# A change to a kernel

A Trainium2 kernel in Tile. Each change is traced through the code before it is run; then its result is given, and at the end why.

## The inputs

The reference program's inputs, by name, type and shape:

~~~text
x: float32 [4, 1024, 512]
cond_1024: float32 [4, 512]
mask_BxS_bf1: bool [4, 1024]
L0_cond_torus_dist: float32 [1, 1024, 1024]
L0_cond_ln1_g: float32 [512]
L0_cond_ln1_b: float32 [512]
L0_cond_Wqkv: float32 [512, 1536]
L0_cond_Wout: float32 [512, 512]
L0_cond_torus_scale: float32 [16]
L0_cond_ln2_g: float32 [512]
L0_cond_ln2_b: float32 [512]
L0_cond_W1: float32 [512, 2048]
L0_cond_b1: float32 [2048]
L0_cond_W2: float32 [2048, 512]
L0_cond_b2: float32 [512]
L0_cond_Wt: float32 [512, 1024]
L0_cond_bt: float32 [1024]
L1_cond_g1: float32 [512]
L1_cond_w_ada1: float32 [1024, 512]
L1_cond_b_ada1: float32 [1024]
L1_cond_w_qkv: float32 [1536, 512]
L1_cond_b_qkv: float32 [1536]
L1_cond_w_proj: float32 [512, 512]
L1_cond_b_proj: float32 [512]
L1_cond_g2: float32 [512]
L1_cond_w_ada2: float32 [1024, 512]
L1_cond_b_ada2: float32 [1024]
L1_cond_w_fc1: float32 [2048, 512]
L1_cond_b_fc1: float32 [2048]
L1_cond_w_fc2: float32 [512, 2048]
L1_cond_b_fc2: float32 [512]
~~~

## The kernel

This version passes the check below. Parts that the changes do not touch are left out, as marked.

~~~python
from contextlib import ExitStack
import concourse.bass as bass
import concourse.tile as tile
from concourse import mybir
from concourse._compat import with_exitstack
from concourse.masks import make_identity
F32 = mybir.dt.float32
BF16 = mybir.dt.bfloat16
U8 = mybir.dt.uint8
AF = mybir.ActivationFunctionType
ALU = mybir.AluOpType
AX = mybir.AxisListType
PSUM = bass.MemoryType.PSUM
DRAM = bass.MemoryType.DRAM
P = 128
B, L, D, H, F = 4, 1024, 512, 16, 2048
HD = D // H
KT = D // P
FT = F // P
LT = L // P
NT = B * LT
NHG = D // P
HPG = H // NHG
QC = 256
NQ = QC // P
EPS = 1e-5
RMS_EPS = 1e-6
FMAX = 3.0e38
BIG = 1e30
MAGIC = 12582912.0
SCALE = float(HD) ** -0.5
ALL = {
# ... lines 33 to 35 left out
def two_blocks(ctx: ExitStack, tc: tile.TileContext, a: dict, out: bass.AP):
    nc = tc.nc
    const = ctx.enter_context(tc.tile_pool(name="const", bufs=1))
    dram = ctx.enter_context(tc.tile_pool(name="dram", bufs=1, space=DRAM))
    def column(name, n):
        t = const.tile([P, n], F32, name=f"col_{name}")
        nc.scalar.dma_start(t, a[name].rearrange("(t p) -> p t", p=P))
        return t
    def row(pool, name, parts=P):
        v = a[name]
        t = pool.tile([parts, v.shape[0]], F32, name=f"row_{name}")
        nc.scalar.dma_start(t, v.partition_broadcast(parts))
        return t
    ident = const.tile([P, P], F32, name="ident")
    make_identity(nc, ident)
    identb = const.tile([P, P], BF16, name="identb")
    nc.vector.tensor_copy(identb, ident)
    ones = const.tile([P, P], F32, name="ones")
    nc.gpsimd.memset(ones, 1.0)
    onesb = const.tile([P, P], BF16, name="onesb")
    nc.gpsimd.memset(onesb, 1.0)
    eps_ln = const.tile([P, 1], F32, name="eps_ln")
    nc.gpsimd.memset(eps_ln, EPS)
    eps_rms = const.tile([P, 1], F32, name="eps_rms")
    nc.gpsimd.memset(eps_rms, RMS_EPS)
    g1c, b1c = column("L0_cond_ln1_g", KT), column("L0_cond_ln1_b", KT)
    g2c, b2c = column("L0_cond_ln2_g", KT), column("L0_cond_ln2_b", KT)
    btc = column("L0_cond_bt", 2 * KT)
    bf1c = column("L0_cond_b1", FT)
    tscale = row(const, "L0_cond_torus_scale")
    mod_a = const.tile([P, KT, B], F32, name="mod_a")
    mod_b = const.tile([P, KT, B], F32, name="mod_b")
    ada_rows = {
        n: [dram.tile([2, D], F32, name=f"ada{n}_{b}") for b in range(B)] for n in (1, 2)
    }
    squares = const.tile([P, NT], F32, name="squares")
    wf1 = dram.tile([P, KT, F], BF16, name="wf1_q")
    wf2 = dram.tile([P, FT, D], BF16, name="wf2_q")
    x1, x2, x3 = (
        [dram.tile([P, D], F32, name=f"x{n}_{t}") for t in range(NT)] for n in (1, 2, 3)
    )
    def copy(i, o, x):
        if i % 2:
            nc.vector.tensor_copy(o, x)
        else:
            nc.scalar.copy(o, x)
    def norm_stats(small, xs):
        n = len(xs)
        mv = small.tile([P, n, 2], F32, name="mv")
        for i, x in enumerate(xs):
            st = small.tile([P, 6], F32, name="bnst")
            nc.vector.bn_stats(st, x)
            nc.vector.bn_aggr(mv[:, i, :], st)
        rstd = small.tile([P, n], F32, name="rstd")
        nc.scalar.activation(rstd, mv[:, :, 1], AF.Sqrt, bias=eps_ln)
        nc.vector.reciprocal(rstd, rstd)
        return mv, rstd
    def quantise(small, src, dst, wmean, deq):
        am = small.tile([src.shape[0], 1], F32, name="am")
        nc.vector.tensor_reduce(am, src, AX.X, ALU.max, apply_absolute_value=True)
        s = factors(small, am, wmean, deq)
        nc.vector.tensor_scalar(src, src, s, MAGIC, ALU.mult, ALU.add)
        nc.gpsimd.tensor_scalar(dst, src, 1.0, -MAGIC, ALU.mult, ALU.add)
    def factors(small, am, wmean, deq):
        n = am.shape[0]
        nc.vector.tensor_scalar(am, am, EPS, 1.0 / 127.0, ALU.max, ALU.mult)
        s = small.tile([n, 1], F32, name="qs")
        nc.vector.reciprocal(s, am)
        nc.vector.tensor_scalar_mul(deq, am, wmean[:n])
        return s
    def ternary(stage, small, psum, mean, src, dst):
        shape = list(src[0].shape)
        size = shape[1] * shape[2]
        def load(view):
            w = stage.tile([P, F], F32, name="wpiece")[:, :size]
            nc.sync.dma_start(w.rearrange("p (m n) -> p m n", m=shape[1]), view)
            return w
        part = small.tile([P, len(src)], F32, name="part", tag="part")
# ... lines 114 to 122 left out
        tot = psum.tile([P, len(src)], F32, name="tot", tag="mm")
# ... lines 124 to 126 left out
        s = small.tile([P, 1], F32, name="ws", tag="ws")
        nc.vector.reciprocal(s, mean)
        w = load(src[0])
        for t in range(len(src)):
# ... lines 131 to 134 left out
            if isinstance(dst[t], tuple):
                q = stage.tile([P, F], BF16, name="wpiece_q", bufs=1)[:, :size]
# ... lines 137 to 144 left out
    def attention(pools, parts, softmax, clean, masked, pieces, early):
        small, pts, ots, op, ps_s, ps_mm, ps_acc = pools
        begin, half, exp = softmax
        stats, prep, qkv, project = parts
        heads, sums, pt, es, lows, o_tiles, mask, accs = {}, {}, {}, {}, {}, {}, {}, {}
        def start(u, j):
            es[u, j] = begin(u[0], u[1], u[2] * NQ + u[3], j)
        def scores(u, c):
            b, hg, qc, qi = u
            qt = qc * NQ + qi
            if c == 0:
                if qi == 0:
                    sums[b, hg, qc] = small.tile([P, NQ, HPG], F32, name="sums")
                lows[u] = small.tile([P, HPG, 2], F32, name="low")
            qT, kT, _ = heads[b, hg]
            s = [ps_s.tile([P, 512], F32, name="scores", tag="s") for _ in range(HPG)]
# ... lines 161 to 175 left out
        def weigh(u, j):
            exp(es[u, j], lows[u][:, j, 1:2], sums[u[:3]][:, u[3], j : j + 1])
        def turn(u, j, h2, engine):
            b, hg, qc, qi = u
            if qi == 0:
                pt[b, hg, qc, j, h2] = pts.tile([P, LT // 2, QC], F32, name="pt", tag=f"pt{h2}")
            tr = ps_mm.tile([P, LT // 2, P], F32, name="tr", tag="mm")
            for k in range(LT // 2):
                nc.tensor.transpose(
                    tr[:, k, :], es[u, j][:, bass.ts(h2 * (LT // 2) + k, P)], ident
                )
            engine(pt[b, hg, qc, j, h2][:, :, bass.ts(qi, P)], tr)
        def product(pair, k):
            b, hg, qc = pair
            if k == 0:
                accs[pair] = ps_acc.tile([P, 2, QC], F32, name="acc", tag="acc")
            acc, v = accs[pair][:, 0, :], heads[b, hg][2]
            for j in range(HPG):
                nc.tensor.matmul(
                    acc[j * HD : (j + 1) * HD, :],
                    lhsT=v[:, k, j * HD : (j + 1) * HD],
                    rhs=pt[b, hg, qc, j, k // (LT // 2)][:, k % (LT // 2), :],
                    start=(k == 0), stop=(k == LT - 1),
                )
        def take(pair):
            o_t = ots.tile([P, QC], F32, name="o_t")
            clean(o_t, accs[pair][:, 0, :])
            r = sums.pop(pair)
            nc.vector.reciprocal(r, r)
            nc.vector.tensor_scalar_max(r, r, 0.0)
            return pair, o_t, r
        def back(pair, o_t, r):
            b, hg, qc = pair
            tr = accs.pop(pair)[:, 1, :].rearrange("p (n q) -> p n q", n=NQ)
            for q in range(NQ):
                nc.tensor.transpose(tr[:, q, :], o_t[:, bass.ts(q, P)], ident)
            for q in range(NQ):
                if hg == 0:
                    o_tiles[b, qc * NQ + q] = op.tile([P, D], F32, name="o")
                nc.vector.tensor_tensor(
                    o_tiles[b, qc * NQ + q][:, bass.ts(hg, P)].rearrange(
                        "p (j d) -> p j d", j=HPG
                    ),
                    tr[:, q, :].rearrange("p (j d) -> p j d", j=HPG),
                    r[:, q, :].unsqueeze(2).to_broadcast([P, HPG, HD]),
                    ALU.mult,
                )
        units = [
# ... lines 224 to 230 left out
        SL = 8
        n_stats, n_prep, n_qkv, n_proj = pieces
        plan = {}
        def spread(gen, n, first, last):
            slots = [s for s in range(first, last) if s % SL > 5 or (s % 4 and s // SL % 2 == 0)]
            for p in range(n):
                plan.setdefault(slots[p * len(slots) // n], []).append((gen, 1))
            plan.setdefault(last - 1, []).append((gen, 1000))
        def in_turn(*gens):
            gens = list(gens)
            while gens:
                gen = gens.pop(0)
                for free in gen:
                    yield free
                    if free:
                        gens.append(gen)
                        break
        for b in range(B):
            first = b * NHG * nu
            if b:
                at = first - nu
                spread(stats(b), n_stats, SL * (at - 2 * nu), SL * (at - nu if early else at))
                spread(prep(b), n_prep, SL * (at - nu if early else at), SL * (at + 4))
                spread(qkv(b, 0, heads), n_qkv, SL * (at + 4), SL * first)
            for hg in range(1, NHG):
                at = first + (hg - 1) * nu
                gen = qkv(b, hg, heads)
                if b and hg == 1:
                    both = in_turn(project(b - 1, o_tiles), gen)
                    spread(both, n_proj + n_qkv, SL * (at + 2) + 2, SL * (at + nu))
                else:
                    spread(gen, n_qkv, SL * (at + 1), SL * (at + nu))
        end = len(units)
        spread(project(B - 1, o_tiles), n_proj, SL * (end + 2) + 2, SL * (end + nu))
        for gen in (stats(0), prep(0), qkv(0, 0, heads)):
            for _ in gen:
                pass
        mask[0] = masked(0)
        for j in range(HPG):
            start(units[0], j)
        ready = None
        with tc.manual_schedule(engines=ALL):
            for i in range(end + nu):
                now = units[i] if i < end else None
                old = units[i - 1] if 0 < i <= end else None
                pair = units[i - 3][:3] if i % 2 and 3 <= i < end + 3 else None
                for c in range(2):
                    if now:
                        scores(now, c)
                    if c:
                        groups = (2, 0), (3, 0), (2, 1), (3, 1)
                        exps = [(now, 0), (now, 1)] if now else []
                        steps = (), (4, 5, 6, 7), (), ()
                    else:
                        groups = (0, 0), (0, 1), (1, 0), (1, 1)
                        exps = [(old, 2), (old, 3)] if old else []
                        steps = (), (0, 1, 2, 3), (), ()
                    for k in range(4):
# ... lines 289 to 301 left out
                        elif ready and k == 0:
                            back(*ready)
                            ready = None
                        for gen, n in plan.get(SL * i + 4 * c + k, ()):
                            for _ in range(n):
                                if next(gen, None) is None:
                                    break
                    if i + 1 < end:
                        after = units[i + 1]
                        if c == 0 and after[0] not in mask:
                            mask[after[0]] = masked(after[0])
                        for j in (0, 1) if c == 0 else (2, 3):
                            start(after, j)
    def exponentials(e, low, total):
        nc.scalar.activation(e, e, AF.Exp, bias=low, scale=-1.0, accum_out=total)
    with ExitStack() as st:
        wp = st.enter_context(tc.tile_pool(name="l0w", bufs=1))
        wqkv = wp.tile([P, KT, 3 * D], F32, name="wqkv")
        wout = wp.tile([P, KT, D], F32, name="wout")
        xp = st.enter_context(tc.tile_pool(name="l0x", bufs=5))
        def load_x(b, t):
            x = xp.tile([P, D], F32, name="x_in")
            nc.sync.dma_start(x, a["x"][b, bass.ts(t, P), :])
            return x
        with tc.tile_pool(name="mod", bufs=1) as ap, tc.tile_pool(
            name="mod_ps", bufs=1, space=PSUM
        ) as ps:
            gT = ap.tile([P, KT, B], F32, name="gT")
            nc.sync.dma_start(gT, a["condT"].rearrange("(t p) b -> p t b", p=P))
            wt = ap.tile([P, KT, 2 * D], F32, name="wt")
            nc.sync.dma_start(wt, a["L0_cond_Wt"].rearrange("(t p) n -> p t n", p=P))
            nc.scalar.activation(gT, gT, AF.Gelu_apprx_tanh)
            tp_ps = ps.tile([P, 2 * KT, B], F32, name="tp_ps", tag="mm")
            for m in range(2 * KT):
                for k in range(KT):
                    nc.tensor.matmul(
                        tp_ps[:, m, :],
                        lhsT=wt[:, k, bass.ts(m, P)],
                        rhs=gT[:, k, :],
                        start=(k == 0),
                        stop=(k == KT - 1),
                    )
            tp = ap.tile([P, 2 * KT, B], F32, name="tp")
            nc.vector.tensor_tensor(
                tp, tp_ps, btc.unsqueeze(2).to_broadcast([P, 2 * KT, B]), ALU.add
            )
            for o, v in ((mod_a, g1c), (mod_b, b1c)):
                nc.vector.scalar_tensor_tensor(
                    o, tp[:, :KT, :], 1.0, v.unsqueeze(2).to_broadcast([P, KT, B]),
                    ALU.add, ALU.mult,
                )
            nc.vector.tensor_tensor(mod_b, mod_b, tp[:, KT:, :], ALU.add)
        for k in range(KT):
            nc.sync.dma_start(wqkv[:, k, :], a["L0_cond_Wqkv"][bass.ts(k, P), :])
        nc.sync.dma_start(wout, a["L0_cond_Wout"].rearrange("(t p) n -> p t n", p=P))
        tmp = st.enter_context(tc.tile_pool(name="l0t", bufs=2))
        hp = st.enter_context(tc.tile_pool(name="l0h", bufs=1))
        qkvp = st.enter_context(tc.tile_pool(name="l0qkv", bufs=2))
        dp = st.enter_context(tc.tile_pool(name="l0d", bufs=2))
        sp = st.enter_context(tc.tile_pool(name="l0s", bufs=9))
        pts = st.enter_context(tc.tile_pool(name="l0pt", bufs=6))
        op = st.enter_context(tc.tile_pool(name="l0o", bufs=LT))
        small = st.enter_context(tc.tile_pool(name="l0small", bufs=4))
        ps_s = st.enter_context(tc.tile_pool(name="l0ps_s", bufs=4, space=PSUM))
        ps_mm = st.enter_context(tc.tile_pool(name="l0ps_mm", bufs=3, space=PSUM))
        ps_acc = st.enter_context(tc.tile_pool(name="l0ps_acc", bufs=1, space=PSUM))
        hT, rows = {}, {}
        def masked(b):
            m8 = tmp.tile([P, L], U8, name="m8", bufs=1)
            nc.sync.dma_start(m8, a["mask"][b].partition_broadcast(P))
            m = tmp.tile([P, L], BF16, name="maskb")
            nc.gpsimd.tensor_scalar(m, m8, -BIG, BIG, ALU.mult, ALU.add)
            return m
        def stats(b):
            mv = small.tile([P, LT, 2], F32, name="mv")
            for t in range(LT):
                st = small.tile([P, 6], F32, name="bnst")
                nc.vector.bn_stats(st, load_x(b, t))
                nc.vector.bn_aggr(mv[:, t, :], st)
                yield True
            rstd = small.tile([P, LT], F32, name="rstd")
            nc.scalar.activation(rstd, mv[:, :, 1], AF.Sqrt, bias=eps_ln)
            nc.vector.reciprocal(rstd, rstd)
            rows[b] = mv, rstd
            yield True
        def prep(b):
            mv, rstd = rows.pop(b)
            hT[b] = hp.tile([P, KT, L], F32, name="hT")
            xs = []
            for t in range(LT):
                x = load_x(b, t)
                nc.vector.tensor_scalar(
                    x, x, mv[:, t, 0:1], rstd[:, t : t + 1], ALU.subtract, ALU.mult
                )
                xs.append(x)
                yield True
                if t % 4 < 3:
                    continue
                yield True
                yield True
                for k in range(KT):
                    tr = ps_mm.tile([P, 4, P], F32, name="tr_x", tag="mm")
                    for i in range(4):
                        nc.tensor.transpose(tr[:, i, :], xs[i][:, bass.ts(k, P)], ident)
                    nc.scalar.activation(
                        hT[b][:, k, bass.ts(t // 4, 512)],
                        tr.rearrange("p t q -> p (t q)"),
                        AF.Identity,
                        scale=mod_a[:, k, b : b + 1],
                        bias=mod_b[:, k, b : b + 1],
                    )
                    yield True
                xs = []
        def qkv(b, hg, heads):
            qT = qkvp.tile([P, L], F32, name="qT")
            kT = qkvp.tile([P, L], F32, name="kT")
            v = qkvp.tile([P, LT, P], F32, name="v")
            heads[b, hg] = qT, kT, v
            for half in range(2):
                for n, o in ((0, qT), (1, kT)):
                    mm = ps_mm.tile([P, 512], F32, name="qk_ps", tag="mm")
                    for k in range(KT):
                        nc.tensor.matmul(
                            mm,
                            lhsT=wqkv[:, k, bass.ds(n * D + hg * P, P)],
                            rhs=hT[b][:, k, bass.ts(half, 512)],
                            start=(k == 0),
                            stop=(k == KT - 1),
                        )
                        if k < KT - 1:
                            yield False
                    if n == 0:
                        nc.scalar.mul(o[:, bass.ts(half, 512)], mm, -SCALE)
                    else:
                        nc.vector.tensor_copy(o[:, bass.ts(half, 512)], mm)
                    yield True
                mm = ps_mm.tile([P, 4, P], F32, name="v_ps", tag="mm")
                for i in range(4):
                    for k in range(KT):
                        nc.tensor.matmul(
                            mm[:, i, :],
                            lhsT=hT[b][:, k, bass.ts(half * 4 + i, P)],
                            rhs=wqkv[:, k, bass.ds(2 * D + hg * P, P)],
                            start=(k == 0),
                            stop=(k == KT - 1),
                        )
                    if i < 3:
                        yield False
                nc.scalar.copy(v[:, half * 4 : half * 4 + 4, :], mm)
                yield True
        dists = {}
        def begin(b, hg, qt, j):
            if j == 0:
                dists[qt] = dp.tile([P, L], F32, name="dist")
                nc.sync.dma_start(dists[qt], a["L0_cond_torus_dist"][0, bass.ts(qt, P), :])
            h = hg * HPG + j
            e = sp.tile([P, L], F32, name="e")
            nc.gpsimd.tensor_scalar(
                e, dists[qt], tscale[:, h : h + 1], 1.0, ALU.mult, ALU.mult
            )
            return e
        def half_l0(e, low, c, s):
            e = e[:, bass.ts(c, 512)]
            nc.vector.tensor_tensor_reduce(
                out=e, in0=s, in1=e, op0=ALU.add, op1=ALU.min, scale=1.0,
                scalar=low[:, 0:1] if c else 3.0e38, accum_out=low[:, c : c + 1],
            )
        def clean(o, x):
            nc.vector.tensor_scalar(o, x, -FMAX, FMAX, ALU.max, ALU.min)
        def project(b, o_tiles):
            def turned(t):
                o = o_tiles.pop((b, t))
                tr = ps_mm.tile([P, KT, P], F32, name="tr_ot", tag="mm")
                for k in range(KT):
                    nc.tensor.transpose(tr[:, k, :], o[:, bass.ts(k, P)], ident)
                oT = tmp.tile([P, KT, P], F32, name="oT")
                copy(t, oT, tr)
                return oT
            oT = turned(0)
            yield True
            for t in range(LT):
                x = load_x(b, t)
                after = turned(t + 1) if t + 1 < LT else None
                yield True
                mm = ps_mm.tile([P, D], F32, name="out_ps", tag="mm")
                for k in range(KT):
                    nc.tensor.matmul(
                        mm, lhsT=oT[:, k, :], rhs=wout[:, k, :],
                        start=(k == 0), stop=(k == KT - 1),
                    )
                    if k == 1:
                        yield False
                nc.vector.tensor_tensor(x, mm, x, ALU.add)
                nc.sync.dma_start(x1[b * LT + t], x)
                oT = after
                yield True
        attention(
            (small, pts, tmp, op, ps_s, ps_mm, ps_acc), (stats, prep, qkv, project),
            (begin, half_l0, exponentials), clean, masked,
            (LT + 1, LT + 2 * KT + 4, 24, 1 + 3 * LT), early=False,
        )
    w1p = ctx.enter_context(tc.tile_pool(name="l1w", bufs=1))
    wq1 = w1p.tile([P, KT, NHG, 3 * P], BF16, name="wq1")
    wp1 = w1p.tile([P, KT, D], BF16, name="wp1")
    mv2 = w1p.tile([P, NT, 2], F32, name="mv2")
    rms2 = w1p.tile([P, NT], F32, name="rms2")
    means = {n: w1p.tile([P, 1], F32, name=f"mean_{n}") for n in ("q", "p", "a1", "a2", 1, 2)}
    xqT, deqs = {}, {}
    def modulate(pool, x, rstd, rows):
        xn = pool.tile([P, D], F32, name="xn")
        nc.vector.scalar_tensor_tensor(xn, x, rstd, rows[:, 0, :], ALU.mult, ALU.mult)
        nc.gpsimd.tensor_tensor(xn, xn, rows[:, 1, :], ALU.add)
        return xn
    def ada_load(pool, n, b):
        t = pool.tile([P, 2, D], F32, name="ada")
        for i in range(2):
            nc.sync.dma_start(t[:, i, :], ada_rows[n][b][i].partition_broadcast(P))
        return t
    def row_scale(b, n):
        at = slice(b * LT, (b + n) * LT)
        mean, r = mv2[:, at, 0], rms2[:, at]
        nc.vector.tensor_tensor(r, mean, mean, ALU.mult)
        nc.vector.tensor_tensor(r, r, mv2[:, at, 1], ALU.add)
        nc.scalar.activation(r, r, AF.Sqrt, bias=eps_rms)
        nc.vector.reciprocal(r, r)
    def turn_bf16(psum, q, dst):
        tr = psum.tile([P, KT, P], BF16, name="tr_q", tag="mm")
        for k in range(KT):
            nc.tensor.transpose(tr[:, k, :], q[:, bass.ts(k, P)], identb)
        nc.scalar.copy(dst, tr)
    def quantised_input(b, pools):
        adap, xp, tmp, small, psum, home = pools
        rows = ada_load(adap, 1, b)
        xqT[b] = home.tile([P, KT, L], BF16, name="xqT")
        deqs[b] = w1p.tile([P, LT], F32, name="deqs", bufs=2)
        xns, xqs = {}, {}
        for t in range(LT + 4):
            if t < LT:
                at = b * LT + t
                x = xp.tile([P, D], F32, name="xr")
                nc.sync.dma_start(x, x2[at])
                xns[t] = modulate(tmp, x, rms2[:, at : at + 1], rows)
            if 0 <= t - 2 < LT:
                xqs[t - 2] = tmp.tile([P, D], BF16, name="xq")
# ... lines 546 to 551 left out
    TB = 4
    with ExitStack() as st:
        wp = st.enter_context(tc.tile_pool(name="f0w", bufs=1))
        w1 = wp.tile([P, KT, F], F32, name="w1")
        w2 = wp.tile([P, FT, D], F32, name="w2")
        hp = st.enter_context(tc.tile_pool(name="f0h", bufs=2))
        xp = st.enter_context(tc.tile_pool(name="f0x", bufs=2 * TB))
        xin = st.enter_context(tc.tile_pool(name="f0xin", bufs=2))
        tmp = st.enter_context(tc.tile_pool(name="f0t", bufs=3))
        stage = st.enter_context(tc.tile_pool(name="f0st", bufs=2))
        adap = st.enter_context(tc.tile_pool(name="f0ada", bufs=1))
        small = st.enter_context(tc.tile_pool(name="f0small", bufs=2))
        ps_mm = st.enter_context(tc.tile_pool(name="f0ps", bufs=4, space=PSUM))
        ps_acc = st.enter_context(tc.tile_pool(name="f0ps_acc", bufs=1, space=PSUM))
        b2r = row(wp, "L0_cond_b2")
        def groups(name, m):
            view = a[name].rearrange("(t p) n -> p t n", p=P)
            return [view[:, bass.ts(t, m), :] for t in range(view.shape[1] // m)]
        def modulation(n, cqT, c_deq):
            wb = adap.tile([P, KT, 2 * D], BF16, name="wada")
# ... lines 572 to 577 left out
            deq = adap.tile([B, 1], F32, name="deq_a")
            nc.vector.tensor_tensor(deq, c_deq, means[f"a{n}"][:B], ALU.mult)
            emb = adap.tile([B, 2, D], F32, name="emb")
            yield
            for half in range(2):
                yield
                e_ps = ps_mm.tile([B, D], F32, name="e_ps", tag="mm")
# ... lines 585 to 597 left out
        def beside():
# ... lines 599 to 602 left out
            c = adap.tile([B, D], F32, name="cond")
            nc.sync.dma_start(c, a["cond_1024"])
            one = adap.tile([P, 1], F32, name="one")
            nc.gpsimd.memset(one, 1.0)
            yield
            cq = adap.tile([B, D], BF16, name="cq")
            c_deq = adap.tile([B, 1], F32, name="c_deq")
            quantise(small, c, cq, one, c_deq)
            yield
            cqT_ps = ps_mm.tile([P, KT, B], BF16, name="cqT_ps", tag="mm")
            for k in range(KT):
                nc.tensor.transpose(cqT_ps[:, k, :], cq[:, bass.ts(k, P)], identb[:B, :B])
            cqT = adap.tile([P, KT, B], BF16, name="cqT")
# ... lines 616 to 629 left out
        def norm(blk):
            xs = []
            for i in range(TB):
                x = xp.tile([P, D], F32, name="xr")
# ... lines 634 to 637 left out
            for i in range(TB):
                x = tmp.tile([P, D], F32, name="xh", bufs=4)
# ... lines 640 to 644 left out
        def turn(xh, hT, k):
            tr = ps_mm.tile([P, TB, P], F32, name="tr", tag="mm")
            for i in range(TB):
                nc.tensor.transpose(tr[:, i, :], xh[i][:, bass.ts(k, P)], ident)
            nc.vector.tensor_scalar(
                hT[:, k, :], tr.rearrange("p t q -> p (t q)"),
                g2c[:, k : k + 1], b2c[:, k : k + 1], ALU.mult, ALU.add,
            )
        def first(hT, hid, f):
            mm = ps_mm.tile([P, TB * P], F32, name="h_ps", tag="mm")
            for k in range(KT):
                nc.tensor.matmul(
                    mm, lhsT=w1[:, k, bass.ts(f, P)], rhs=hT[:, k, :],
                    start=(k == 0), stop=(k == KT - 1),
                )
            hid[f] = tmp.tile([P, TB * P], F32, name="hid")
            nc.scalar.activation(hid[f], mm, AF.Gelu_apprx_tanh, bias=bf1c[:, f : f + 1])
        def second(accs, hid, f):
            g = hid.pop(f)
            for i in range(TB):
                nc.tensor.matmul(
                    accs[i], lhsT=g[:, bass.ts(i, P)], rhs=w2[:, f, :],
                    start=(f == 0), stop=(f == FT - 1),
                )
        def finish(blk, xs, accs):
            for i in range(TB):
                x = xs[i]
                nc.vector.tensor_tensor(x, accs[i], x, ALU.add)
                nc.gpsimd.tensor_tensor(x, x, b2r, ALU.add)
                nc.sync.dma_start(x2[blk * TB + i], x)
        def measure(blk, xs):
            for i in range(TB):
                bn = small.tile([P, 6], F32, name="bnst")
                nc.vector.bn_stats(bn, xs[i])
                nc.vector.bn_aggr(mv2[:, blk * TB + i, :], bn)
        nblk = NT // TB
        xs, xh = norm(0)
# ... lines 682 to 688 left out
        hT = hp.tile([P, KT, TB * P], F32, name="hT")
# ... lines 690 to 692 left out
        with tc.manual_schedule(engines=ALL):
            hid, done = {}, None
            for blk in range(nblk):
                accs = [ps_acc.tile([P, D], F32, name=f"acc{i}") for i in range(TB)]
                for f in range(FT):
# ... lines 698 to 702 left out
                    if f == 4 and blk + 1 < nblk:
                        xs_next, xh = norm(blk + 1)
                        hT_next = hp.tile([P, KT, TB * P], F32, name="hT")
# ... lines 706 to 717 left out
    with ExitStack() as st:
        sp = st.enter_context(tc.tile_pool(name="a1s", bufs=9))
        pts = st.enter_context(tc.tile_pool(name="a1pt", bufs=6))
        qkvp = st.enter_context(tc.tile_pool(name="a1qkv", bufs=2))
        hp = st.enter_context(tc.tile_pool(name="a1h", bufs=1))
        cp = st.enter_context(tc.tile_pool(name="a1c", bufs=1))
        bq = row(cp, "b_qkv")
        bp = row(cp, "L1_cond_b_proj")
        adap = st.enter_context(tc.tile_pool(name="a1ada", bufs=1))
        tmp = st.enter_context(tc.tile_pool(name="a1t", bufs=3))
        xp = st.enter_context(tc.tile_pool(name="a1x", bufs=5))
        op = st.enter_context(tc.tile_pool(name="a1o", bufs=LT))
        small = st.enter_context(tc.tile_pool(name="a1small", bufs=4))
        ps_s = st.enter_context(tc.tile_pool(name="a1ps_s", bufs=4, space=PSUM))
        ps_mm = st.enter_context(tc.tile_pool(name="a1ps_mm", bufs=3, space=PSUM))
        ps_acc = st.enter_context(tc.tile_pool(name="a1ps_acc", bufs=1, space=PSUM))
        def load_x2(b, t):
            x = xp.tile([P, D], F32, name="xr")
            nc.sync.dma_start(x, x2[b * LT + t])
            return x
        row_scale(1, B - 1)
        def stats(b):
            return iter(())
        def prep(b):
            home = hp if b % 2 else w1p
            return quantised_input(b, (adap, xp, tmp, small, ps_mm, home)) if b else iter(())
        def qkv(b, hg, heads):
            qkT = qkvp.tile([P, 2, L], F32, name="qkT")
            v = qkvp.tile([P, LT, P], F32, name="v")
            heads[b, hg] = qkT[:, 0, :], qkT[:, 1, :], v
            cols = bq[:, bass.ts(hg, 3 * P)]
            qks = {}
            for pair in range(LT // 2 + 1):
                if pair < LT // 2:
                    qk = qks[pair] = tmp.tile([P, 2, 2 * P], F32, name="qk", bufs=2)
                    for i in range(2):
                        t = pair * 2 + i
                        mm = ps_mm.tile([P, 3 * P], F32, name="qkv_ps", tag="mm")
                        for k in range(KT):
                            nc.tensor.matmul(
                                mm, lhsT=xqT[b][:, k, bass.ts(t, P)], rhs=wq1[:, k, hg, :],
                                start=(k == 0), stop=(k == KT - 1),
                            )
                        deq = deqs[b][:, t : t + 1]
                        nc.vector.scalar_tensor_tensor(
                            qk[:, i, :], mm[:, : 2 * P], deq, cols[:, : 2 * P],
                            ALU.mult, ALU.add,
                        )
                        nc.vector.scalar_tensor_tensor(
                            v[:, t, :], mm[:, 2 * P :], deq, cols[:, 2 * P :],
                            ALU.mult, ALU.add,
                        )
                        yield True
                if pair == 0:
                    continue
                qk = qks.pop(pair - 1)
                tr = ps_mm.tile([P, 2, 2, P], F32, name="tr_qk", tag="mm")
                for n in range(2):
                    for i in range(2):
                        nc.tensor.transpose(tr[:, n, i, :], qk[:, i, bass.ts(n, P)], ident)
                nc.scalar.copy(
                    qkT[:, :, bass.ts(pair - 1, 2 * P)], tr.rearrange("p n i q -> p n (i q)")
                )
                yield True
        def begin(b, hg, qt, j):
            return sp.tile([P, L], F32, name="e")
        def half_l1(e, low, c, s):
            nc.vector.tensor_scalar(
                e[:, bass.ts(c, 512)], s, -SCALE, low[:, 0:1] if c else 3.0e38,
                ALU.mult, ALU.min, accum_out=low[:, c : c + 1],
            )
        def project(b, o_tiles):
            oqs, oqTs, deq, xs = {}, {}, {}, {}
            for t in range(LT + 4):
                if t < LT:
                    oqs[t] = tmp.tile([P, D], BF16, name="xq")
                    deq[t] = small.tile([P, 1], F32, name="deq")
                    quantise(small, o_tiles.pop((b, t)), oqs[t], means["p"], deq[t])
                if 0 <= t - 1 < LT:
                    oqTs[t - 1] = tmp.tile([P, KT, P], BF16, name="oqT")
                    turn_bf16(ps_mm, oqs.pop(t - 1), oqTs[t - 1])
                    xs[t - 1] = load_x2(b, t - 1)
                if 0 <= t - 3 < LT:
                    mm = ps_mm.tile([P, D], F32, name="out_ps", tag="mm")
                    for k in range(KT):
                        nc.tensor.matmul(
                            mm, lhsT=oqTs[t - 3][:, k, :], rhs=wp1[:, k, :],
                            start=(k == 0), stop=(k == KT - 1),
                        )
                    x = xs[t - 3]
                    nc.vector.scalar_tensor_tensor(x, mm, deq[t - 3], x, ALU.mult, ALU.add)
                    nc.gpsimd.tensor_tensor(x, x, bp, ALU.add)
                    nc.sync.dma_start(x3[b * LT + t - 3], x)
                if 0 <= t - 4:
                    at = b * LT + t - 4
                    sq = tmp.tile([P, D], F32, name="sq", bufs=1)
                    nc.scalar.activation(
                        sq, xs.pop(t - 4), AF.Square, accum_out=squares[:, at : at + 1]
                    )
                yield True
        attention(
            (small, pts, tmp, op, ps_s, ps_mm, ps_acc), (stats, prep, qkv, project),
            (begin, half_l1, exponentials), nc.scalar.copy, lambda b: None,
            (0, LT + 4, 12, LT + 4), early=True,
        )
    with ExitStack() as st:
        wp = st.enter_context(tc.tile_pool(name="f1w", bufs=1))
        w1 = wp.tile([P, KT, F], BF16, name="wf1")
        w2 = wp.tile([P, FT, D], BF16, name="wf2")
        b1r = row(wp, "L1_cond_b_fc1")
        b2r = row(wp, "L1_cond_b_fc2")
        magic = wp.tile([P, 1], F32, name="magic")
        nc.gpsimd.memset(magic, MAGIC)
        small = st.enter_context(tc.tile_pool(name="f1small", bufs=6))
        ps_h = st.enter_context(tc.tile_pool(name="f1ps_h", bufs=2, space=PSUM))
        ps_tr = st.enter_context(tc.tile_pool(name="f1ps_tr", bufs=2, space=PSUM))
        ps_o = st.enter_context(tc.tile_pool(name="f1ps_o", bufs=2, space=PSUM))
        adap = st.enter_context(tc.tile_pool(name="f1ada", bufs=2))
        tmp = st.enter_context(tc.tile_pool(name="f1t", bufs=3))
        xp = st.enter_context(tc.tile_pool(name="f1x", bufs=LT + 2))
        rows, xs, xns, xqs, xqTs, hs, hqs, hqTs, outs = {}, {}, {}, {}, {}, {}, {}, {}, {}
        HALF = F // 2
        rstd = wp.tile([P, NT], F32, name="rms_f")
        nc.scalar.activation(rstd, squares, AF.Sqrt, bias=eps_rms, scale=1.0 / D)
        nc.vector.reciprocal(rstd, rstd)
        for k in range(KT):
            nc.sync.dma_start(w1[:, k, :], wf1[:, k, :])
        def normed(t):
            if t % LT == 0:
                rows[t // LT] = ada_load(adap, 2, t // LT)
            xs[t] = xp.tile([P, D], F32, name="xr")
            nc.sync.dma_start(xs[t], x3[t])
            xns[t] = modulate(tmp, xs[t], rstd[:, t : t + 1], rows[t // LT])
        def quantised(t):
            xn = xns.pop(t)
            am = small.tile([P, 1], F32, name="am")
            nc.vector.tensor_reduce(am, xn, AX.X, ALU.max, apply_absolute_value=True)
            deq = small.tile([P, 1], F32, name="deq_x")
            s = factors(small, am, means[1], deq)
            nc.scalar.activation(xn, xn, AF.Identity, bias=magic, scale=s)
            xq = tmp.tile([P, D], BF16, name="xq")
            nc.scalar.activation(xq, xn, AF.Copy, bias=-MAGIC)
            xqs[t] = xq, deq
        def turned(t):
            xq, deq = xqs.pop(t)
            tr = ps_tr.tile([P, KT, P], BF16, name="tr_x", tag="tr")
            for k in range(KT):
                nc.tensor.transpose(tr[:, k, :], xq[:, bass.ts(k, P)], identb)
            xqT = tmp.tile([P, KT, P], BF16, name="xqT")
            nc.scalar.copy(xqT, tr)
            xqTs[t] = xqT, deq
        def hidden(t, half):
            xqT, deq = xqTs[t]
            if half == 0:
                hs[t] = tmp.tile([P, F], F32, name="h")
            mm = ps_h.tile([P, 2, 512], F32, name="h_ps")
# ... lines 874 to 886 left out
        def hidden_quantised(t):
            h = hs.pop(t)
            am = small.tile([P, 1], F32, name="am")
            nc.vector.tensor_reduce(am, h, AX.X, ALU.max, apply_absolute_value=True)
            deq = small.tile([P, 1], F32, name="deq_h")
            s = factors(small, am, means[2], deq)
            nc.gpsimd.tensor_scalar(h, h, s, MAGIC, ALU.mult, ALU.add)
            hq = tmp.tile([P, F], BF16, name="hq")
            nc.gpsimd.tensor_scalar(hq, h, 1.0, -MAGIC, ALU.mult, ALU.add)
            hqs[t] = hq, deq
        def hidden_turned(t):
            hq, deq = hqs.pop(t)
            hqT = tmp.tile([P, FT, P], BF16, name="hqT")
            for half in range(2):
                tr = ps_tr.tile([P, FT // 2, P], BF16, name="tr_h", tag="tr")
                for k in range(FT // 2):
                    nc.tensor.transpose(
                        tr[:, k, :], hq[:, bass.ts(half * (FT // 2) + k, P)], identb
                    )
                nc.scalar.copy(hqT[:, bass.ts(half, FT // 2), :], tr)
            hqTs[t] = hqT, deq
        def second(t):
            hqT, deq = hqTs.pop(t)
            mm = ps_o.tile([P, D], F32, name="o_ps", tag="o")
            for k in range(FT):
                nc.tensor.matmul(
                    mm, lhsT=hqT[:, k, :], rhs=w2[:, k, :],
                    start=(k == 0), stop=(k == FT - 1),
                )
            outs[t] = mm, deq
        def stored(t):
            mm, deq = outs.pop(t)
            x = xs.pop(t)
            nc.vector.scalar_tensor_tensor(x, mm, deq, x, ALU.mult, ALU.add)
            nc.gpsimd.tensor_tensor(x, x, b2r, ALU.add)
            nc.sync.dma_start(out[t // LT, bass.ts(t % LT, P), :], x)
        with tc.manual_schedule(engines=ALL):
            for i in range(-3, NT + 4):
                def step(part, t, *more):
                    if 0 <= t < NT:
                        part(t, *more)
# ... lines 928 to 939 left out
_PLAIN = [
# ... lines 941 to 946 left out
def kernel(**inputs):
# ... lines 948 to 965 left out
    for name, v in host.items():
        v = _np.ascontiguousarray(v)
        arrays[f"in_{name}_dram"] = v
        args[name] = nc.dram_tensor(
            f"in_{name}_dram", v.shape, mybir.dt.from_np(v.dtype), kind="ExternalInput"
        ).ap()
    out = nc.dram_tensor("out_0_dram", (B, L, D), F32, kind="ExternalOutput").ap()
# ... lines 973 to 977 left out
~~~

## The check

Each version is built for the chip and then run in the instruction-level simulator with its race detector on. The run must end, and the outputs must be finite and agree with the reference within bounds. A version can fail by a data race, a semaphore race, a deadlock, NaN or inf, wrong values, a read of memory that it has not written, or a refusal by the build. The simulator fills memory that was never written with NaN and refuses most reads of bytes that still belong to an earlier tile. Tile gives a tile its slot at its first write; tiles of one tag take their slots in the order in which the code first writes them, while other ready work may be reordered; a deadlock over slots is found when the kernel is built.

## Change 1, to the kernel above

~~~diff
--- before.py
+++ after.py
@@ -37,10 +37,6 @@
     nc = tc.nc
     const = ctx.enter_context(tc.tile_pool(name="const", bufs=1))
     dram = ctx.enter_context(tc.tile_pool(name="dram", bufs=1, space=DRAM))
-    def column(name, n):
-        t = const.tile([P, n], F32, name=f"col_{name}")
-        nc.scalar.dma_start(t, a[name].rearrange("(t p) -> p t", p=P))
-        return t
     def row(pool, name, parts=P):
         v = a[name]
         t = pool.tile([parts, v.shape[0]], F32, name=f"row_{name}")
@@ -58,10 +54,19 @@
     nc.gpsimd.memset(eps_ln, EPS)
     eps_rms = const.tile([P, 1], F32, name="eps_rms")
     nc.gpsimd.memset(eps_rms, RMS_EPS)
-    g1c, b1c = column("L0_cond_ln1_g", KT), column("L0_cond_ln1_b", KT)
-    g2c, b2c = column("L0_cond_ln2_g", KT), column("L0_cond_ln2_b", KT)
-    btc = column("L0_cond_bt", 2 * KT)
-    bf1c = column("L0_cond_b1", FT)
+    vectors = {
+        "L0_cond_bt": 2 * KT, "L0_cond_ln1_g": KT, "L0_cond_ln1_b": KT, "L0_cond_ln2_g": KT,
+        "L0_cond_ln2_b": KT, "L0_cond_b1": FT,
+    }
+    nv = sum(vectors.values())
+    vrows = const.tile([nv, P], F32, name="vrows")
+    vcols = const.tile([P, nv], F32, name="vcols")
+    columns, at = [], 0
+    for name, n in vectors.items():
+        nc.scalar.dma_start(vrows[at : at + n, :], a[name].rearrange("(t p) -> t p", p=P))
+        columns.append(vcols[:, at : at + n])
+        at += n
+    btc, g1c, b1c, g2c, b2c, bf1c = columns
     tscale = row(const, "L0_cond_torus_scale")
     mod_a = const.tile([P, KT, B], F32, name="mod_a")
     mod_b = const.tile([P, KT, B], F32, name="mod_b")
@@ -229,7 +234,7 @@
         ]
         nu = L // P
         SL = 8
-        n_stats, n_prep, n_qkv, n_proj = pieces
+        n_stats, n_prep, n_qkv, n_proj, n_begun, late = pieces
         plan = {}
         def spread(gen, n, first, last):
             slots = [s for s in range(first, last) if s % SL > 5 or (s % 4 and s // SL % 2 == 0)]
@@ -262,9 +267,13 @@
                     spread(gen, n_qkv, SL * (at + 1), SL * (at + nu))
         end = len(units)
         spread(project(B - 1, o_tiles), n_proj, SL * (end + 2) + 2, SL * (end + nu))
-        for gen in (stats(0), prep(0), qkv(0, 0, heads)):
-            for _ in gen:
-                pass
+        begun = qkv(0, 0, heads)
+        for gen, n in ((stats(0), 1000), (prep(0), 1000), (begun, n_begun)):
+            for _ in range(n):
+                if next(gen, None) is None:
+                    break
+        for s, n in enumerate(late):
+            plan.setdefault(s, []).insert(0, (begun, n))
         mask[0] = masked(0)
         for j in range(HPG):
             start(units[0], j)
@@ -314,6 +323,14 @@
                             start(after, j)
     def exponentials(e, low, total):
         nc.scalar.activation(e, e, AF.Exp, bias=low, scale=-1.0, accum_out=total)
+    def turned_input(hT, b, k, c, xs, psum):
+        tr = psum.tile([P, 4, P], F32, name="tr_x", tag="mm")
+        for i in range(4):
+            nc.tensor.transpose(tr[:, i, :], xs[i][:, bass.ts(k, P)], ident)
+        nc.scalar.activation(
+            hT[:, k, bass.ts(c, 512)], tr.rearrange("p t q -> p (t q)"), AF.Identity,
+            scale=mod_a[:, k, b : b + 1], bias=mod_b[:, k, b : b + 1],
+        )
     with ExitStack() as st:
         wp = st.enter_context(tc.tile_pool(name="l0w", bufs=1))
         wqkv = wp.tile([P, KT, 3 * D], F32, name="wqkv")
@@ -323,56 +340,109 @@
             x = xp.tile([P, D], F32, name="x_in")
             nc.sync.dma_start(x, a["x"][b, bass.ts(t, P), :])
             return x
-        with tc.tile_pool(name="mod", bufs=1) as ap, tc.tile_pool(
-            name="mod_ps", bufs=1, space=PSUM
-        ) as ps:
-            gT = ap.tile([P, KT, B], F32, name="gT")
-            nc.sync.dma_start(gT, a["condT"].rearrange("(t p) b -> p t b", p=P))
-            wt = ap.tile([P, KT, 2 * D], F32, name="wt")
-            nc.sync.dma_start(wt, a["L0_cond_Wt"].rearrange("(t p) n -> p t n", p=P))
-            nc.scalar.activation(gT, gT, AF.Gelu_apprx_tanh)
-            tp_ps = ps.tile([P, 2 * KT, B], F32, name="tp_ps", tag="mm")
-            for m in range(2 * KT):
-                for k in range(KT):
-                    nc.tensor.matmul(
-                        tp_ps[:, m, :],
-                        lhsT=wt[:, k, bass.ts(m, P)],
-                        rhs=gT[:, k, :],
-                        start=(k == 0),
-                        stop=(k == KT - 1),
-                    )
-            tp = ap.tile([P, 2 * KT, B], F32, name="tp")
-            nc.vector.tensor_tensor(
-                tp, tp_ps, btc.unsqueeze(2).to_broadcast([P, 2 * KT, B]), ALU.add
-            )
-            for o, v in ((mod_a, g1c), (mod_b, b1c)):
-                nc.vector.scalar_tensor_tensor(
-                    o, tp[:, :KT, :], 1.0, v.unsqueeze(2).to_broadcast([P, KT, B]),
-                    ALU.add, ALU.mult,
-                )
-            nc.vector.tensor_tensor(mod_b, mod_b, tp[:, KT:, :], ALU.add)
-        for k in range(KT):
-            nc.sync.dma_start(wqkv[:, k, :], a["L0_cond_Wqkv"][bass.ts(k, P), :])
-        nc.sync.dma_start(wout, a["L0_cond_Wout"].rearrange("(t p) n -> p t n", p=P))
         tmp = st.enter_context(tc.tile_pool(name="l0t", bufs=2))
         hp = st.enter_context(tc.tile_pool(name="l0h", bufs=1))
         qkvp = st.enter_context(tc.tile_pool(name="l0qkv", bufs=2))
         dp = st.enter_context(tc.tile_pool(name="l0d", bufs=2))
         sp = st.enter_context(tc.tile_pool(name="l0s", bufs=9))
-        pts = st.enter_context(tc.tile_pool(name="l0pt", bufs=6))
-        op = st.enter_context(tc.tile_pool(name="l0o", bufs=LT))
         small = st.enter_context(tc.tile_pool(name="l0small", bufs=4))
         ps_s = st.enter_context(tc.tile_pool(name="l0ps_s", bufs=4, space=PSUM))
         ps_mm = st.enter_context(tc.tile_pool(name="l0ps_mm", bufs=3, space=PSUM))
         ps_acc = st.enter_context(tc.tile_pool(name="l0ps_acc", bufs=1, space=PSUM))
-        hT, rows = {}, {}
+        with tc.tile_pool(name="mod", bufs=1) as ap, tc.manual_schedule(engines=ALL):
+            TQ = 2 * D // 4
+            gT = ap.tile([P, KT, B], F32, name="gT")
+            nc.sync.dma_start(gT, a["condT"].rearrange("(t p) b -> p t b", p=P))
+            xs = [ap.tile([P, D], F32, name=f"x0_{t}") for t in range(LT)]
+            wt = ap.tile([P, KT, 2 * D], F32, name="wt")
+            for t in range(4):
+                nc.sync.dma_start(xs[t], a["x"][0, bass.ts(t, P), :])
+            for k in range(KT):
+                nc.scalar.dma_start(wt[:, k, :], a["L0_cond_Wt"][bass.ts(k, P), :])
+            for t in range(4, LT):
+                nc.sync.dma_start(xs[t], a["x"][0, bass.ts(t, P), :])
+            wq = a["L0_cond_Wqkv"].rearrange("(t p) (m n) -> p t m n", p=P, m=3)
+            wq_sb = wqkv.rearrange("p t (m n) -> p t m n", m=3)
+            for k in range(KT):
+                nc.sync.dma_start(wq_sb[:, k, :, :P], wq[:, k, :, :P])
+            m0 = tmp.tile([P, L], U8, name="m8", bufs=1)
+            nc.sync.dma_start(m0, a["mask"][0].partition_broadcast(P))
+            dist0 = dp.tile([P, L], F32, name="dist")
+            nc.sync.dma_start(dist0, a["L0_cond_torus_dist"][0, :P, :])
+            for k in range(KT):
+                nc.sync.dma_start(wq_sb[:, k, :, P:], wq[:, k, :, P:])
+            nc.sync.dma_start(wout, a["L0_cond_Wout"].rearrange("(t p) n -> p t n", p=P))
+            nc.scalar.activation(gT, gT, AF.Gelu_apprx_tanh)
+            v_ps = ps_mm.tile([P, nv], F32, name="v_ps", tag="mm")
+            nc.tensor.transpose(v_ps, vrows, ident[:nv, :nv])
+            nc.vector.tensor_copy(vcols, v_ps)
+            mv = ap.tile([P, LT, 2], F32, name="mv0")
+            rstd = ap.tile([P, LT], F32, name="rstd0")
+            def measure(t):
+                bn = small.tile([P, 6], F32, name="bnst")
+                nc.vector.bn_stats(bn, xs[t])
+                nc.vector.bn_aggr(mv[:, t, :], bn)
+            def normed(ts):
+                at = slice(ts[0], ts[-1] + 1)
+                nc.scalar.activation(rstd[:, at], mv[:, at, 1], AF.Sqrt, bias=eps_ln)
+                nc.vector.reciprocal(rstd[:, at], rstd[:, at])
+                for t in ts:
+                    nc.vector.tensor_scalar(
+                        xs[t], xs[t], mv[:, t, 0:1], rstd[:, t : t + 1],
+                        ALU.subtract, ALU.mult,
+                    )
+            for t in range(4):
+                measure(t)
+            normed(range(4))
+            tp4 = ps_mm.tile([P, TQ], F32, name="tp4", tag="mm")
+            for k in range(KT):
+                for j in range(4):
+                    nc.tensor.matmul(
+                        tp4[j * 32 : j * 32 + B, :], lhsT=gT[:, k, :],
+                        rhs=wt[:, k, bass.ts(j, TQ)], start=(k == 0), stop=(k == KT - 1),
+                    )
+            tpr = ap.tile([P, TQ], F32, name="tpr")
+            for j in range(4):
+                nc.vector.tensor_copy(tpr[j * 32 : j * 32 + B, :], tp4[j * 32 : j * 32 + B, :])
+            tp_ps = ps_mm.tile([P, 2 * KT, B], F32, name="tp_ps", tag="mm")
+            for m in range(2 * KT):
+                j, n = m * P // TQ, m * P % TQ
+                rows4 = slice(j * 32, j * 32 + B)
+                nc.tensor.transpose(
+                    tp_ps[:, m, :], tpr[rows4, n : n + P], ident[rows4, rows4]
+                )
+            tp = ap.tile([P, 2 * KT, B], F32, name="tp")
+            nc.vector.tensor_tensor(
+                tp, tp_ps, btc.unsqueeze(2).to_broadcast([P, 2 * KT, B]), ALU.add
+            )
+            for o, v in ((mod_a, g1c), (mod_b, b1c)):
+                nc.vector.scalar_tensor_tensor(
+                    o, tp[:, :KT, :], 1.0, v.unsqueeze(2).to_broadcast([P, KT, B]),
+                    ALU.add, ALU.mult,
+                )
+            nc.vector.tensor_tensor(mod_b, mod_b, tp[:, KT:, :], ALU.add)
+            for t in range(4, LT):
+                measure(t)
+            normed(range(4, LT))
+            hT0 = hp.tile([P, KT, L], F32, name="hT")
+            for c in range(2):
+                for k in range(KT):
+                    turned_input(hT0, 0, k, c, xs[4 * c : 4 * c + 4], ps_mm)
+        pts = st.enter_context(tc.tile_pool(name="l0pt", bufs=6))
+        op = st.enter_context(tc.tile_pool(name="l0o", bufs=LT))
+        hT, rows = {0: hT0}, {}
         def masked(b):
-            m8 = tmp.tile([P, L], U8, name="m8", bufs=1)
-            nc.sync.dma_start(m8, a["mask"][b].partition_broadcast(P))
+            if b == 0:
+                m8 = m0
+            else:
+                m8 = tmp.tile([P, L], U8, name="m8", bufs=1)
+                nc.sync.dma_start(m8, a["mask"][b].partition_broadcast(P))
             m = tmp.tile([P, L], BF16, name="maskb")
             nc.gpsimd.tensor_scalar(m, m8, -BIG, BIG, ALU.mult, ALU.add)
             return m
         def stats(b):
+            if b == 0:
+                return
             mv = small.tile([P, LT, 2], F32, name="mv")
             for t in range(LT):
                 st = small.tile([P, 6], F32, name="bnst")
@@ -385,6 +455,8 @@
             rows[b] = mv, rstd
             yield True
         def prep(b):
+            if b == 0:
+                return
             mv, rstd = rows.pop(b)
             hT[b] = hp.tile([P, KT, L], F32, name="hT")
             xs = []
@@ -400,16 +472,7 @@
                 yield True
                 yield True
                 for k in range(KT):
-                    tr = ps_mm.tile([P, 4, P], F32, name="tr_x", tag="mm")
-                    for i in range(4):
-                        nc.tensor.transpose(tr[:, i, :], xs[i][:, bass.ts(k, P)], ident)
-                    nc.scalar.activation(
-                        hT[b][:, k, bass.ts(t // 4, 512)],
-                        tr.rearrange("p t q -> p (t q)"),
-                        AF.Identity,
-                        scale=mod_a[:, k, b : b + 1],
-                        bias=mod_b[:, k, b : b + 1],
-                    )
+                    turned_input(hT[b], b, k, t // 4, xs, ps_mm)
                     yield True
                 xs = []
         def qkv(b, hg, heads):
@@ -449,11 +512,14 @@
                         yield False
                 nc.scalar.copy(v[:, half * 4 : half * 4 + 4, :], mm)
                 yield True
-        dists = {}
+        dists, ahead = {}, [dist0]
         def begin(b, hg, qt, j):
             if j == 0:
-                dists[qt] = dp.tile([P, L], F32, name="dist")
-                nc.sync.dma_start(dists[qt], a["L0_cond_torus_dist"][0, bass.ts(qt, P), :])
+                if ahead:
+                    dists[qt] = ahead.pop()
+                else:
+                    dists[qt] = dp.tile([P, L], F32, name="dist")
+                    nc.sync.dma_start(dists[qt], a["L0_cond_torus_dist"][0, bass.ts(qt, P), :])
             h = hg * HPG + j
             e = sp.tile([P, L], F32, name="e")
             nc.gpsimd.tensor_scalar(
@@ -498,7 +564,7 @@
         attention(
             (small, pts, tmp, op, ps_s, ps_mm, ps_acc), (stats, prep, qkv, project),
             (begin, half_l0, exponentials), clean, masked,
-            (LT + 1, LT + 2 * KT + 4, 24, 1 + 3 * LT), early=False,
+            (LT + 1, LT + 2 * KT + 4, 24, 1 + 3 * LT, 12, [2] * 6), early=False,
         )
     w1p = ctx.enter_context(tc.tile_pool(name="l1w", bufs=1))
     wq1 = w1p.tile([P, KT, NHG, 3 * P], BF16, name="wq1")
@@ -818,7 +884,7 @@
         attention(
             (small, pts, tmp, op, ps_s, ps_mm, ps_acc), (stats, prep, qkv, project),
             (begin, half_l1, exponentials), nc.scalar.copy, lambda b: None,
-            (0, LT + 4, 12, LT + 4), early=True,
+            (0, LT + 4, 12, LT + 4, 8, [1] * 4), early=True,
         )
     with ExitStack() as st:
         wp = st.enter_context(tc.tile_pool(name="f1w", bufs=1))
~~~

### Trace

1. The diff, hunk by hunk.
- `column` removed; six vectors DMA'd into `vrows` [40,128]; `btc`..`bf1c` become views of `vcols` [128,40].
- `pieces` gains `n_begun`, `late`.
- `qkv(0, 0, heads)` advanced only `n_begun` yields; the rest goes to `plan` slots 0..len(late)-1.
- `turned_input` factored out (tag "mm").
- The `mod` block moves after most pools, under `manual_schedule`: `xs` x8, `wt`, split `wqkv` loads, `m0`, `dist0`, `v_ps`, `tp4`, `tpr`, `tp_ps`, `hT0`; `pts`, `op` open afterwards.
- `masked(0)` uses `m0`; `stats(0)`, `prep(0)` return; `begin` pops `dist0`.
- Layer 0 passes 12, [2]*6; layer 1 passes 8, [1]*4.

2. `vcols`. nv = 8+4+4+4+4+16 = 40. The dict order matches `btc, g1c, b1c, g2c, b2c, bf1c`. `vrows[t,p] = vec[t*128+p]`, so the transpose gives `vcols[p,t]`, the old layout. `nc.vector.tensor_copy(vcols, v_ps)` precedes the first reader, the `btc` add. All 40 rows are written by the DMAs.

3. SBUF peak. Inside `mod`: `xs` 16 KiB, `wt` 16 KiB, `tpr` 1 KiB, under 1 KiB more. Afterwards `pts` (2 tags x 6 x 4 KiB = 48 KiB) and `op` (16 KiB) take 64 KiB. The block's peak lies about 30 KiB below the attention peak. `vrows` adds 512 bytes; the total cannot be formed exactly. PSUM is 4+3+1 = 8 banks, with no `mod_ps` left.

4. `wqkv`. `wq_sb[:, k, :, :P]` fills columns m*512+0..127 (head group 0); `P:` fills the rest. Both cover all 1536 columns for k = 0..3.

5. `tp4`: do the four groups clear each other's bits? Outputs start at partitions 0, 32, 64, 96, four partitions each, 256 fp32 columns, one bank. The Trainium skill, "PSUM — Partial Sum Buffer", says `first_mm` clears only the quadrants written, and groups in different quadrants are independent. At k = 0 each j starts its own quadrant; k = 1..3 accumulate. All inputs start at partition 0, so these are column tiles, the pattern of `product` with `acc[j * HD : (j + 1) * HD, :]`. The copies read only rows j*32..j*32+3, all written.

6. `tp_ps` indices. m = 0,1: j = 0, n = 0,128; m = 2,3: j = 1; m = 4,5: j = 2; m = 6,7: j = 3, n = 0,128. Column j*256+n = m*128, so `tp_ps[p,m,b]` is the old value. `ident[rows4, rows4]` is a 4x4 identity starting at the same partition as `tpr[rows4]`.

7. `tp_ps` bank: do the eight transposes collide? Operands start at partitions 0, 32, 64, 96 with K = 4, and the start partition of the operands picks the row tile. So m = 1 and m = 2 are different row tiles. All eight write `tp_ps` ([128, 8, 4] fp32, 128 bytes per partition, one bank), on all 128 partitions, so every quadrant is shared. The same PSUM page says different row tiles may not write one bank at the same time, that software must synchronise them, and that error 1004 was measured at 4 or more fp32 columns per matmul; each write here has B = 4 columns. Tile gives two TensorE instructions queue order only, which does not suffice across row tiles. The Trainium skill, "TensorE: Matmul & The Clock Gate", says matmuls start and end in program order, yet different row tiles run concurrently, a few ns apart.

8. Does any line separate them? The loop holds only the transposes. Transpose m = 2 waits on the `tpr` copy for j = 1, a VectorE event, which says nothing of transpose m = 1 finishing. The columns are disjoint (`tp_ps[:, m, :]`), which does not help for a bank collision. There is no separate tile per j and no manual dependency. The pairs (1,2), (3,4), (5,6) are unordered writes to one bank on every schedule: a PSUM bank conflict. The old code used K = 128 from partition 0, a single row tile. `v_ps` before and `tr_x` after are other live tiles, and slot reuse waits on their VectorE readers.

9. Statistics. `measure(0..3)` writes `mv[:, 0:4]` before `normed(range(4))`; 4..7 likewise. `turned_input` reads `mod_a`, `mod_b` after they are written, and c = 0,1 with k = 0..3 fill all of `hT0`. Tag "mm" tiles in this block are each consumed before later ones need the 3 slots.

10. Early tiles. `m0` (tag m8, bufs 1) is read by `masked(0)`, before `masked(1)` writes. The first `begin` call is `start(units[0], 0)`, with qt 0 if the left-out `units` starts at (0,0,0,0); `dist0` holds rows 0..127. `stats(0)` and `prep(0)` remain generators and end at once.

11. Layer 0 deferral. One half yields 4+4+4 = 12, so 24 in all, matching `n_qkv`. `n_begun` = 12 writes columns 0..511 of `qT`, `kT` and `v[:, 0:4]`. Slots 0,1: `qT` second half (yields 13-16, stored at 16). Slots 2,3: `kT` second half, stored at yield 20. Slots 4,5: `v[:, 4:8]`, copied at yield 24. 12+12 = 24, complete. `scores(now, 1)` at i = 0 follows slot 3. The body of `scores` is left out; `half_l0` takes `bass.ts(c, 512)`, consistent with c = 1 first needing the second `kT` half. `product` first runs at i = 3.

12. Slot pressure there. An open `qk_ps` spans slots 0-1 and 2-3, `v_ps` slots 4-5. At i = 0 `old` is None, so by the printed group lists `turn` has no unit; lines 289-301 are left out. The next generator starts at `SL * (at + 1)` = 8, after the last late slot.

13. Layer 1 deferral. Yields: pair 0 gives 2, pairs 1-3 give 3 each, pair 4 gives 1; total 12. After 8 yields: pair 2's transpose is done, storing `qkT` blocks 0 and 1 (columns 0..511). Slots 0,1: t = 6,7; slot 2: block 2; slot 3: block 3. All are issued before `scores(now, 1)`. `qk` (bufs 2): pair 3 reuses pair 1's slot, freed at yield 8.

14. Weighing. Layouts, counts and first writes close on printed lines; the deferral rests partly on the left-out `scores`. The one open fault is step 7: row-tiled transposes sharing the bank of `tp_ps`, met before attention starts and independent of schedule. A build refusal of the small transposes at partition 96 is possible but unsupported by a printed rule. The forecast is a PSUM bank conflict reported as a race.

Verdict before the run: it fails with a data race (chance of passing: 24 in 100).

### Result

The version failed with a data race.

~~~text
PsumBankConflict: PSUM bank conflict (core 0): PE WRITE(tp_ps_316) and the earlier PE WRITE(tp_ps_316) both use PSUM bank 5, partitions 0-31, and nothing orders them: the earlier instruction is PE instruction #19 and engine PE is only synchronized with PE instructions through #17. PSUM collision: two Tensor Engine matmuls from different row tiles (stationary operands at SBUF partitions 0 and 32, tiling mode 32x128) write the same PSUM bank quadrant (partitions 0-127 and 0-127) without ordering. The PE array runs different row tiles of one tiling mode concurrently; on trn2 this is NRT error 1004 (PSUM_COLLISION) at 4 or more fp32 columns per matmul and silently wrong sums at 1-2 columns.
Prior Instruction I-318 :  PE Matmult out=[dt.float32@tp_ps_316_set+4:[[32, 128], [1, 4]]] in=[dt.float32@ident_60_set:[[128, 4], [1, 4]], dt.float32@tpr_311_set+128:[[256, 4], [1, 128]]] start_tensor_calc=True stop_tensor_calc=True is_transpose=True tile_size=(32, 128) tile_position=(0, 0) 
Current Instruction I-319 :  PE Matmult wait:S[DVE_49]>=17 out=[dt.float32@tp_ps_316_set+8:[[32, 128], [1, 4]]] in=[dt.float32@ident_60_set+4128:[[128, 4], [1, 4]], dt.float32@tpr_311_set+8192:[[256, 4], [1, 128]]] start_tensor_calc=True stop_tensor_calc=True is_transpose=True tile_size=(32, 128) tile_position=(32, 0) 
~~~

## Trying a fix

Steps 7 and 8 already found this fault: I-318 is the m = 1 transpose at tile_position (0, 0), I-319 the m = 2 one at (32, 0). Both write `tp_ps`, bank 5, and DVE_49>=17 orders only the `tpr` copy. Each row tile needs its own live PSUM tile.

~~~diff
--- before.py
+++ after.py
@@ -405,15 +405,18 @@
             for j in range(4):
                 nc.vector.tensor_copy(tpr[j * 32 : j * 32 + B, :], tp4[j * 32 : j * 32 + B, :])
-            tp_ps = ps_mm.tile([P, 2 * KT, B], F32, name="tp_ps", tag="mm")
-            for m in range(2 * KT):
-                j, n = m * P // TQ, m * P % TQ
+            tp = ap.tile([P, 2 * KT, B], F32, name="tp")
+            TM = TQ // P
+            for j in range(4):
                 rows4 = slice(j * 32, j * 32 + B)
-                nc.tensor.transpose(
-                    tp_ps[:, m, :], tpr[rows4, n : n + P], ident[rows4, rows4]
-                )
-            tp = ap.tile([P, 2 * KT, B], F32, name="tp")
-            nc.vector.tensor_tensor(
-                tp, tp_ps, btc.unsqueeze(2).to_broadcast([P, 2 * KT, B]), ALU.add
-            )
+                tp_ps = ps_mm.tile([P, TM, B], F32, name="tp_ps", tag="mm")
+                for n in range(TM):
+                    nc.tensor.transpose(
+                        tp_ps[:, n, :], tpr[rows4, bass.ts(n, P)], ident[rows4, rows4]
+                    )
+                nc.vector.tensor_tensor(
+                    tp[:, j * TM : (j + 1) * TM, :], tp_ps,
+                    btc[:, j * TM : (j + 1) * TM].unsqueeze(2).to_broadcast([P, TM, B]),
+                    ALU.add,
+                )
             for o, v in ((mod_a, g1c), (mod_b, b1c)):
                 nc.vector.scalar_tensor_tensor(
~~~

Each `tp_ps` now holds two transposes of one row tile, for which queue order is enough. The tag "mm" has 3 slots; the fourth tile reuses the first one's slot only after its `nc.vector.tensor_tensor` has read it, and that add needs nothing later, so no deadlock arises. PSUM stays at 8 banks, and columns 2j and 2j+1 of `tp` keep their values. The remaining risk lies in the deferred `qkv` work and left-out lines, which the first fault may have hidden. Chance of passing: 80 in 100.

The patched version passed the check.

The run confirms that one `tp_ps` tile per row tile closes the conflict and that the deferred `qkv` work holds in the simulator; the patched version was not run on a chip. The patch cures the fault and keeps the change. It gives up the single add for four, and the last pair of transposes waits for the first pair's add.

"Each row tile needs its own live PSUM tile" is too strong: ordering the row tiles, or transposing in one row tile, would also do.

## Why change 1 failed

The rule is in the message and in the Trainium skill, "PSUM — Partial Sum Buffer", which agree: row tiles of one tiling mode may not write one bank quadrant unsynchronised, and disjoint columns do not help. B = 4 meets the column count for error 1004, so a chip would be exposed to it (not run).

The kernel before the change also filled `tp_ps` with back-to-back matmuls, but all had K = 128 from partition 0, one row tile.

The trace in hindsight. Steps 7 and 8 decided it and named the pair (1,2), which the message confirms.

Step 12 is false in "The next generator starts at `SL * (at + 1)` = 8": the range begins at 8, but the filter in `spread` admits 14 first. Its conclusion stands. Step 8 is false in "their VectorE readers" for `tr_x`, which `turned_input` reads with `nc.scalar.activation`; of the two tiles, VectorE reads `v_ps`, and the finding on `tp_ps` does not rest on it.

Step 14's doubt about a refusal at partition 96 is settled: the kernel was built, and the patched version keeps those transposes and passed. Steps 10 to 13 rested partly on the left-out `units`, `scores` and loop body. The patched version keeps that deferral, so it holds in the simulator. The trace named no second fault, and the run showed none.

To carry over. When a change adds matmuls or transposes whose SBUF operands start at different 32-partition offsets, check whether their outputs share a PSUM bank and quadrant; disjoint columns and queue order do not separate row tiles.
